# A change to a kernel

A Trainium2 kernel in raw Bass. Each change is traced through the code before it is run; then its result is given, and at the end why.

## The inputs

From the reference program:

~~~python
kernel_name = 'mk_vit_tower_cls_d2_tok_img768_r4_31c7b2'
~~~

The reference program's inputs, by name, type and shape:

~~~text
x: float32 [32, 3, 128, 128]
cls_tok: float32 [1, 1, 192]
L0_tok_a1_n1g: float32 [147]
L0_tok_a1_n1b: float32 [147]
L0_tok_a1_kqvw: float32 [147, 192]
L0_tok_a1_kqvb: float32 [192]
L0_tok_a1_projw: float32 [64, 64]
L0_tok_a1_projb: float32 [64]
L0_tok_a1_n2g: float32 [64]
L0_tok_a1_n2b: float32 [64]
L0_tok_a1_w1: float32 [64, 64]
L0_tok_a1_b1: float32 [64]
L0_tok_a1_w2: float32 [64, 64]
L0_tok_a1_b2: float32 [64]
L0_tok_a1_w: float32 [32, 64]
L0_tok_a2_n1g: float32 [576]
L0_tok_a2_n1b: float32 [576]
L0_tok_a2_kqvw: float32 [576, 192]
L0_tok_a2_kqvb: float32 [192]
L0_tok_a2_projw: float32 [64, 64]
L0_tok_a2_projb: float32 [64]
L0_tok_a2_n2g: float32 [64]
L0_tok_a2_n2b: float32 [64]
L0_tok_a2_w1: float32 [64, 64]
L0_tok_a2_b1: float32 [64]
L0_tok_a2_w2: float32 [64, 64]
L0_tok_a2_b2: float32 [64]
L0_tok_a2_w: float32 [32, 64]
L0_tok_proj_w: float32 [576, 192]
L0_tok_proj_b: float32 [192]
L0_attn_QW_w: float32 [192, 192]
L0_attn_QW_b: float32 [192]
L0_attn_KW_w: float32 [192, 192]
L0_attn_KW_b: float32 [192]
L0_attn_VW_w: float32 [192, 192]
L0_attn_VW_b: float32 [192]
L0_attn_OW_w: float32 [192, 192]
L0_attn_OW_b: float32 [192]
L0_ffn_ln1_g: float32 [192]
L0_ffn_ln1_b: float32 [192]
L0_ffn_qkv_w: float32 [576, 192]
L0_ffn_proj_w: float32 [192, 192]
L0_ffn_proj_b: float32 [192]
L0_ffn_ln2_g: float32 [192]
L0_ffn_ln2_b: float32 [192]
L0_ffn_gate_w: float32 [8, 192]
L0_ffn_gate_b: float32 [8]
L0_ffn_w1: float32 [8, 768, 192]
L0_ffn_b1: float32 [8, 768]
L0_ffn_w2: float32 [8, 192, 768]
L0_ffn_b2: float32 [8, 192]
L1_attn_A_w1: float32 [192, 384]
L1_attn_A_b1: float32 [384]
L1_attn_A_w2: float32 [384, 16]
L1_attn_A_b2: float32 [16]
L1_attn_B_w1: float32 [192, 384]
L1_attn_B_b1: float32 [384]
L1_attn_B_w2: float32 [384, 16]
L1_attn_B_b2: float32 [16]
L1_attn_C_w1: float32 [192, 384]
L1_attn_C_b1: float32 [384]
L1_attn_C_w2: float32 [384, 16]
L1_attn_C_b2: float32 [16]
L1_attn_d_w1: float32 [192, 192]
L1_attn_d_b1: float32 [192]
L1_attn_d_w2: float32 [192, 192]
L1_attn_d_b2: float32 [192]
L1_attn_D_param: float32 [192]
L1_attn_log_dt: float32 [192]
L1_ffn_Wg: float32 [8, 192]
L1_ffn_bg: float32 [8]
L1_ffn_W1: float32 [8, 469, 192]
L1_ffn_W2: float32 [8, 469, 192]
L1_ffn_W3: float32 [8, 192, 469]
~~~

## The kernel

This version passes the check below. Parts that the changes do not touch are left out, as marked.

~~~python
from contextlib import ExitStack
import concourse.bass as bass
from concourse import mybir
from concourse.alu_op_type import AluOpType as ALU
ACT = mybir.ActivationFunctionType
F32 = mybir.dt.float32
I32, U32 = mybir.dt.int32, mybir.dt.uint32
AX_X = mybir.AxisListType.X
PARTS = 128
BANK = 512
IMAGES, CHANNELS, SIDE = 32, 3, 128
EMB, FEATS = 64, 32
EPS = 1e-5
def dram(ap, offset, dims):
    return bass.AP(ap.tensor, offset, [list(d) for d in dims])
def spread(ap, axis, n):
    shape = list(ap.shape)
    return ap.unsqueeze(axis).broadcast_to(shape[:axis] + [n] + shape[axis:])
def wait(eng, sem, n):
    if not isinstance(n, int) or n > 0:
        eng.wait_ge(sem, n)
class Stage:
    def __init__(self, nc, ctx, name):
        self.nc, self.ctx, self.name = nc, ctx, name
    def sbuf(self, name, shape, dtype=F32):
        return self.ctx.enter_context(self.nc.sbuf_tensor(f"{self.name}_{name}", shape, dtype))
    def psum(self):
        return self.ctx.enter_context(self.nc.psum_tensor(f"{self.name}_psum", [PARTS, 8 * BANK], F32))
    def sem(self, name):
        return self.nc.alloc_semaphore(name=f"{self.name}_{name}")
# ... lines 31 to 35 left out
class Later:
    KT = [(0, 128), (128, 128), (256, 128), (384, 128), (512, 65)]
    TAPS, DIM_IN = 9, 576
    def __init__(self, nc, ctx, src, w, pw, pb):
        self.nc, self.src, self.w, self.pw, self.pb = nc, src, w, pw, pb
        st = Stage(nc, ctx, "a2w")
        self.ident = st.sbuf("ident", [PARTS, PARTS])
        self.W = st.sbuf("W", [PARTS, 5, 256])
# ... lines 44 to 48 left out
        self.mask = st.sbuf("mask", [PARTS, 4])
        self.mhalf, self.epst = st.sbuf("mhalf", [PARTS, 4]), st.sbuf("eps", [PARTS, 4])
# ... lines 51 to 54 left out
        self.wr2, self.WB = st.sbuf("wr2", [FEATS, 2 * EMB]), st.sbuf("WB", [PARTS, 2 * FEATS])
# ... lines 56 to 58 left out
        self.s_clear, self.s_w, self.s_raw, self.s_brow, self.s_gain, self.s_turn, self.s_wt, self.s_feat = (
            st.sem(n) for n in ("clear", "w", "raw", "brow", "gain", "turn", "wt", "feat"))
# ... lines 61 to 119 left out
        nc, two, three = self.nc, 2 * BANK, 3 * BANK
# ... lines 121 to 144 left out
        nc, two, three = self.nc, 2 * BANK, 3 * BANK
# ... lines 146 to 172 left out
def patches(nc, name, image, rows_c, dst, w, later):
    quads, tiles, steps = 2, 8, IMAGES
    KERN, MAIN, REM, SLOT = 147, 126, 21, 32
    COLS = 256
# ... lines 177 to 181 left out
    with ExitStack() as ctx:
        st = Stage(nc, ctx, name)
        ps = st.psum()
        ident = later.ident
        W = st.sbuf("W", [PARTS, COLS])
# ... lines 187 to 192 left out
        mhalf = st.sbuf("mhalf", [PARTS, 8])
        epst = st.sbuf("eps", [PARTS, 8])
        X = [st.sbuf(f"X{p}", [PARTS, 21, 35]) for p in range(2)]
        H = st.sbuf("H", [PARTS, tiles, MAIN])
        R = st.sbuf("R", [PARTS, tiles, SLOT])
        stats = st.sbuf("stats", [PARTS, tiles, 6])
        mv = st.sbuf("mv", [PARTS, tiles, 2])
        rstd = st.sbuf("rstd", [PARTS, tiles])
        v1 = [st.sbuf(f"v1{p}", [PARTS, tiles, EMB + 1]) for p in range(2)]
        mask = st.sbuf("mask", [PARTS, 4])
# ... lines 203 to 221 left out
            dve.wait_ge(s["stat"], tiles * (i + 1))
# ... lines 223 to 242 left out
        def copy(eng, i, p):
            eng.dma_start(dram(rows_c, i * IMG + 2 * LINE, [(SIDE, CHANNELS), (LINE, SIDE), (1, SIDE)]),
                          dram(image, i * (CHANNELS * SIDE * SIDE), [(SIDE * SIDE, CHANNELS), (SIDE, SIDE), (1, SIDE)])).then_inc(s["copied%d" % p], 16)
        def load(eng, i, p):
            wait(eng, s["norm"], i - 1)
            eng.sem_inc(s["load"], 1)
            eng.wait_ge(s["copied%d" % p], twice(16, i, p))
            eng.sem_inc(s["load"], 1)
            for ob, (x0, n) in enumerate(SPANS):
                eng.dma_start(X[p][32 * ob:32 * ob + 32, :, x0:x0 + n],
                              dram(rows_c, i * IMG + 32 * ob - 2 + x0, [(4 * LINE, 32), (SIDE, 21), (1, n)])).then_inc(s["x_in%d" % p], 16)
# ... lines 254 to 306 left out
            def _(act):
                copy(act, 0, 0)
                act.wait_ge(s["edge"], 1)
                for end in (0, SIDE + 2):
                    act.dma_start(dram(rows_c, end * LINE, [(IMG, IMAGES), (1, 2 * LINE)]), zeros[:]).then_inc(s_pad, 16)
                copy(act, 1, 1)
                act.wait_ge(s_pad, 32)
                for i in range(EARLY):
                    act.wait_ge(s["edge"], i + 2)
                    load(act, i, i)
# ... lines 317 to 440 left out
        one = st.sbuf("one", [PARTS, FEATS])
        same = st.sbuf("same", [PARTS, 4, FEATS])
# ... lines 443 to 462 left out
        def schedule(eng, body, lag, end=steps):
# ... lines 464 to 473 left out
        block = ctx.enter_context(nc.Block())
# ... lines 475 to 484 left out
                sp.sem_inc(s["load"], 1)
# ... lines 486 to 528 left out
            nc.vector.tensor_copy(same[:], spread(one[:], 1, 4)).then_inc(s["same"], 1)
# ... lines 530 to 652 left out
        def _(pe):
# ... lines 654 to 744 left out
            def body(t, p):
# ... lines 746 to 772 left out
                if isinstance(t, int) and steps + 1 <= t < steps + 5:
# ... lines 774 to 776 left out
                    later.tensor(pe, ps, t - steps - 1)
            schedule(pe, body, 5)
# ... lines 779 to 785 stand in the diff
    IN_DMAS, OUT_DMAS, PROJ_DMAS = 12, 4, 6
    PIC = 17 * 17 * EMB
    half = tiles // 2 * PARTS
    TB = (4, 5, 0, 4, 5)
    with ExitStack() as ctx:
        st = Stage(nc, ctx, "a2")
        ps = st.psum()
        ident, W, PW, projw1, w1, w2, b1, b2 = later.ident, later.W, later.PW, later.projw1, later.w1, later.w2, later.b1, later.b2
        projb, mask, mhalf, epst, X = later.projb, later.mask, later.mhalf, later.epst, later.X
# ... lines 795 to 797 left out
        stats = st.sbuf("stats", [PARTS, tiles, 2, 6])
        mv, rstd = pair("mv", [PARTS, tiles, 2]), pair("rstd", [PARTS, tiles])
# ... lines 800 to 822 left out
        PIECES, PER = 5, NTILE // 5
# ... lines 824 to 834 left out
        block = ctx.enter_context(nc.Block())
        @block.sync
        def _(sp):
            def load(i):
                if i >= 2:
                    sp.wait_ge(s["norm"], i - 1)
                    later.load_x(sp, i, range(IN_DMAS))
# ... lines 842 to 870 left out
            for t in range(steps + 8):
                if live(t - 6):
                    store(t - 6)
                if live(t):
                    load(t)
                if live(t - 8):
                    put(t - 8)
                if live(t - 6):
# ... lines 879 to 884 stand in the diff
            for p in range(2):
                nc.gpsimd.memset(hR[p][:, :, EMB - 1:EMB], 1.0).then_inc(s["ones"], 1)
            nc.gpsimd.memset(v1[:, :, EMB:EMB + 1], 1.0).then_inc(s["ones"], 1)
            for p in range(2):
                nc.gpsimd.memset(PX[p][:, dim:width], 1.0).then_inc(s["ones"], 1)
            def root(i):
# ... lines 891 to 895 left out
                nc.gpsimd.tensor_tensor(out[:], out[:], mhalf[:], ALU.pow).then_inc(s["rstd1"], 1)
# ... lines 897 to 929 left out
                dve.wait_ge(s["stat"], tiles * (i + 1))
# ... lines 931 to 1034 left out
            def keep(i, k):
                act.wait_ge(s[f"t{k}"], i + 1)
                wait(act, s["kq"], i - 1)
                n = BANK if k < 4 else half
                nc.scalar.copy(hT[i % 2][:, k, 0:n], ps[:, TB[k] * BANK:TB[k] * BANK + n]).then_inc(s[f"th{k}"], 1)
# ... lines 1040 to 1256 left out
def moments(nc, dve, stats, tmp, s, base):
    a = [stats[:, :, n] for n in range(6)]
    nc.vector.tensor_tensor(tmp[0], a[1], a[4], ALU.add).then_inc(s, 1)
    nc.vector.tensor_tensor(tmp[1], a[1], a[4], ALU.subtract).then_inc(s, 1)
    nc.vector.tensor_tensor(tmp[2], a[2], a[5], ALU.add).then_inc(s, 1)
    dve.wait_ge(s, base + 3)
    nc.vector.tensor_scalar(tmp[0], tmp[0], 0.5, None, ALU.mult).then_inc(s, 1)
    nc.vector.tensor_tensor(tmp[1], tmp[1], tmp[1], ALU.mult).then_inc(s, 1)
    nc.vector.tensor_scalar(tmp[2], tmp[2], 1.0 / DIM, EPS, ALU.mult, ALU.add).then_inc(s, 1)
# ... lines 1266 to 1272 stand in the diff
        ident = st.sbuf("ident", [PARTS, PARTS])
        WO = st.sbuf("WO", [HALF + 1, 2, DIM])
        mask = st.sbuf("mask", [HALF, HG])
        qT = st.sbuf("qT", [HALF, 2, TOKENS])
        kT = st.sbuf("kT", [HALF, 2, TOKENS])
        own = st.sbuf("own", [HALF, 2])
        kown = st.sbuf("kown", [HALF, 2, 2, TOKENS])
        oT = st.sbuf("oT", [HALF + 1, 2, TOKENS])
        v = st.sbuf("v", [SEQ, IMAGES, DIM])
        with ExitStack() as ctx2:
            s2 = Stage(nc, ctx2, name + "_prep")
# ... lines 1284 to 1306 stand in the diff
                return ps[:, (WB + 2) * BANK:(WB + 4) * BANK].rearrange("p (h c) -> p h c", h=2)[:, :, 0:PART]
            def kept(to, b):
# ... lines 1309 to 1342 stand in the diff
                nc.gpsimd.memset(mask[:], 1.0).then_inc(s_mask, 1)
                pool.wait_ge(s_mask, 1)
                nc.gpsimd.affine_select(out=mask[:], in_=mask[:], compare_op=ALU.is_ge, fill=0.0, base=0,
                                        pattern=[[-16, HG]], channel_multiplier=1).then_inc(s_mask, 1)
                pool.wait_ge(s_mask, 2)
# ... lines 1348 to 1353 stand in the diff
                    pool.wait_ge(s_f, 3 * (c + 1))
                    at = slice(COLS * c, COLS * c + COLS)
                    for e in range(2):
                        nc.gpsimd.tensor_scalar(kown[:, :, e, at], kT[:, :, at], own[:, e:e + 1], None, ALU.mult)
# ... lines 1358 to 1387 stand in the diff
                    c = chunk
                    at = COLS * c
                    pe.wait_ge(norm.turned, 2 * (c + 1))
                    wait(pe, s_e, 3 * c)
                    wait(pe, s_f, 3 * c)
                    for h in range(2):
                        p0 = EMB * h
                        nc.tensor.matmul(made(h), W[p0:p0 + EMB, 1, PARTS * h:PARTS * h + PARTS], xT[p0:p0 + EMB, 1, at:at + COLS],
                                         start=True, stop=False)
                    for h in range(2):
                        p0 = EMB * h
# ... lines 1399 to 1408 left out
                for n in range(IMAGES // GROUP):
# ... lines 1410 to 1413 left out
                    for kb in (1, 0):
                        for i in range(GROUP):
                            k, h, x = i // 4, i % 2, (i % 4) // 2
                            bank = 4 * (n % 2) + 2 * k + h
                            rows_ = slice(EMB * h, EMB * h + EMB) if kb else slice(0, PARTS)
                            at = SEQ * (GROUP * n + i)
                            last = nc.tensor.matmul(ps[0:SEQ, bank * BANK + DIM * x:bank * BANK + DIM * x + DIM], xT[rows_, kb, at:at + SEQ],
                                                    W[rows_, kb, VAT:VAT + DIM], start=(kb == 1 and x == 0), stop=(kb == 0 and x == 1), skip_group_check=True)
                            if kb == 0 and i % 4 == 3:
# ... lines 1423 to 1440 stand in the diff
                if second:
                    act.wait_ge(s_t, 4)
                    for kb in range(2):
                        nc.scalar.activation(W[:, kb, :], W[:, kb, :], ACT.Identity, scale=g[:, kb:kb + 1]).then_inc(s_g, 1)
                    nc.scalar.copy(bq[:], ps[:, 0:3]).then_inc(s_g, 1)
                    nc.scalar.copy(vb[:], ps[0:SEQ, 3 * BANK:3 * BANK + DIM]).then_inc(s_g, 1)
                def last_keys(c):
                    for b in range(3):
                        act.wait_ge(s_qk, 3 * c + b + 1)
                        nc.scalar.activation(kept(kT[32 * b:32 * b + 32, 1, COLS * c:COLS * c + COLS], b), made(b)[HALF:PARTS], ACT.Identity,
                                             bias=bq[HALF:PARTS, b:b + 1]).then_inc(s_f, 1)
# ... lines 1452 to 1471 stand in the diff
                        bank = 2 * (n % 4) + h
                        nc.vector.tensor_tensor(v[:, 4 * n + h:4 * n + 4:2, :], ps[0:SEQ, bank * BANK:bank * BANK + 2 * DIM].rearrange("p (x c) -> p x c", x=2),
                                                spread(vb[:], 1, 2), ALU.add).then_inc(s_vs, 1)
        with ExitStack() as ctx2:
            s2 = Stage(nc, ctx2, name + "_images")
            ps = s2.psum()
            PAIRS, MAIN, SLOTS = IMAGES // 2, SEQ - 1, HEADS
            LATE = IMAGES * SLOTS // PARTS
# ... lines 1480 to 1485 left out
            pT = [s2.sbuf(f"pT{p}", [SEQ, SLOTS, 2, SEQ]) for p in range(2)]
            odd = s2.sbuf("odd", [HALF, 2, 2, SEQ])
# ... lines 1488 to 1494 stand in the diff
            s = {n: s2.sem(n) for n in names}
            bS = ps[:, 0:3 * BANK].rearrange("p (j c) -> p j c", j=3)[:, :, 0:4 * SEQ].rearrange("p j (x k) -> p j x k", k=SEQ)
            bA = ps[0:HALF, 6 * BANK:8 * BANK].rearrange("p (n c) -> p n c", n=2)[:, :, 0:4 * SEQ].rearrange("p n (g e q) -> p n g e q", g=2, e=2)
# ... lines 1498 to 1503 stand in the diff
                    n, m = t - 2, t - 3
                    if 0 <= m < PAIRS:
# ... lines 1506 to 1513 left out
            def _(dve):
                last = qT[:].rearrange("p g (i s) -> p g i s", s=SEQ)[:, :, :, MAIN]
                nc.vector.tensor_tensor(lateq[:], spread(last, 3, HG), spread(spread(mask[:], 1, IMAGES), 1, 2), ALU.mult).then_inc(s["lq"], 1)
                for t in range(PAIRS + 5):
# ... lines 1518 to 1537 left out
                    if t == 1:
# ... lines 1539 to 1541 left out
                        nc.vector.tensor_tensor(lS[:], bR, spread(lmx[:], 2, SEQ), ALU.subtract).then_inc(s["lsub"], 1)
                    if t == 2:
                        dve.wait_ge(s["lexp"], 1)
                        nc.vector.reduce_sum(lsum[:], lE[:], axis=AX_X).then_inc(s["lsum"], 1)
# ... lines 1546 to 1552 stand in the diff
                    n, m = t - 3, t - 4
                    if 0 <= n < PAIRS:
                        wait(act, s["av"], n - 1)
# ... lines 1556 to 1578 left out
            def _(pe):
                for t in range(PAIRS + 4):
                    n, m = t - 3, t - 4
                    if t < PAIRS:
                        wait(pe, s["sub"], t)
                        for g in range(2):
                            for i in range(2):
                                at = SEQ * (2 * t + i)
# ... lines 1587 to 1599 left out
                    if t == 1:
                        pe.wait_ge(s["lcol"], 1)
                        for b in range(LATE):
                            last = nc.tensor.transpose(bR[:, b, :], lateS[:, PARTS * b:PARTS * b + PARTS], ident[0:SEQ, 0:SEQ])
                        last.then_inc(s["lrow"], 1)
# ... lines 1605 to 1611 stand in the diff
                        for b in range(3):
                            wait(pe, s["pts"], 3 * (n - 1) + b + 1 if n else 0)
                            for x in range(4):
# ... lines 1615 to 1626 left out
        with ExitStack() as ctx2:
# ... lines 1628 to 1632 left out
            def _(pe):
                for i in range(NTILE):
                    wait(pe, s_res, i - 7)
                    for kb in range(2):
                        last = nc.tensor.matmul(ps[0:TILE, (i % 8) * BANK:(i % 8) * BANK + DIM], oT[0:HALF + kb, kb, TILE * i:TILE * i + TILE],
                                                WO[0:HALF + kb, kb, :], start=(kb == 0), stop=(kb == 1))
                    last.then_inc(s_pr, 1)
            @block.vector
            def _(dve):
                for i in range(NTILE):
                    dve.wait_ge(s_pr, i + 1)
                    nc.vector.tensor_tensor(rows[:, i, :], ps[0:TILE, (i % 8) * BANK:(i % 8) * BANK + DIM], rows[:, i, :], ALU.add).then_inc(s_res, 1)
                    if i >= 1:
                        dve.wait_ge(s_res, i)
                        nc.vector.bn_stats(stats[:, i - 1, :], rows[:, i - 1, :])
                dve.wait_ge(s_res, NTILE)
                nc.vector.bn_stats(stats[:, NTILE - 1, :], rows[:, NTILE - 1, :])
STATE = 16
class NormedColumns:
    BANKS = 2
    PER = 4
    COPIES = 2 * (NTILE // PER)
# ... lines 1655 to 1664 stand in the diff
        self.loaded, self.gains, self.ident_done, self.consts, self.stat, self.moment, self.root, self.normed, self.in_psum, self.turned = (
            st.sem("norm_" + n) for n in ("loaded", "gains", "ident", "consts", "stat", "moment", "root", "normed", "in_psum", "turned"))
    def load(self, sp):
        if self.src is not None:
            sp.dma_start(self.rows[:], dram(self.src, 0, [(DIM, TILE), (TILE * DIM, NTILE), (1, DIM)])).then_inc(self.loaded, 16)
        if self.affine:
            with self.nc.allow_non_contiguous_dma(reason="columns of the norm's gain and bias"):
                for n in range(2):
                    for kb in range(2):
                        sp.dma_start(self.gb[:, n, kb:kb + 1], dram(self.affine[n], HALF * kb, [(1, HALF), (1, 1)])).then_inc(self.gains, 16)
    def constants(self, pool):
        make_identity(self.nc, pool, self.ident, self.ident_done)
        self.nc.gpsimd.memset(self.mhalf[:], -0.5).then_inc(self.consts, 1)
    def ones(self, act, other=None):
        act.wait_ge(self.consts, 1)
        for to in (self.xT if self.halves else None, other):
            if to is not None:
# ... lines 1682 to 1720 stand in the diff
                elif kb == 0:
                    last = self.nc.tensor.transpose(self.ps[:, c:c + TILE], self.xn[:, tile, 0:PARTS], self.ident[0:TILE, 0:TILE])
                else:
                    last = self.nc.tensor.transpose(self.ps[0:EMB, c:c + TILE], self.xn[:, tile, PARTS:DIM], self.ident[0:TILE, 0:TILE])
# ... lines 1725 to 1729 left out
    def copy(self, act, then=None):
# ... lines 1731 to 1749 left out
def state_space(nc, name, rows, known, stats, gains, bandc, w, fetch):
    GROUP = 4 * SEQ
# ... lines 1752 to 1754 left out
    COLS = IMAGES * SPAN
# ... lines 1756 to 1762 left out
    def tokens(t):
        return t.rearrange("p (i c) -> p i c", c=SPAN)[:, :, 1:SPAN]
    with ExitStack() as ctx:
        st = Stage(nc, ctx, name)
        ident = st.sbuf("ident", [PARTS, PARTS])
# ... lines 1768 to 1774 left out
        with ExitStack() as ctx2:
            s2 = Stage(nc, ctx2, name + "_mlp")
            xT = s2.sbuf("xT", [HALF + 1, 2, TOKENS])
# ... lines 1778 to 1791 left out
            xn = s2.sbuf("xn", [TILE, NTILE, DIM])
            ps = s2.psum()
            norm = NormedColumns(nc, s2, ps, None, rows, xT, ident, xn, known=known)
            s_w, s_l1, s_act, s_l2, s_e2, s_sc, s_dt, s_c, s_edge, s_one, s_dtr, s_sel, s_exp, s_cl, s_ln, s_gain, s_skip = (
# ... lines 1796 to 1955 left out
        with ExitStack() as ctx2:
# ... lines 1957 to 1959 left out
            X = [s2.sbuf(f"X{p}", [PARTS, HCOLS]) for p in range(2)]
# ... lines 1961 to 1991 left out
            def _(pool):
                pool.wait_ge(s_rep, 32)
                for n in range(UNITS):
                    _, _, cols = unit(n)
                    pool.wait_ge(s_scan, n + 1)
                    wait(pool, s_acc, n - 1)
                    nc.gpsimd.tensor_tensor(prod[n % 2][:], S[n % 2][:], crep[:, cols], ALU.mult).then_inc(s_prod, 1)
# ... lines 1999 to 2015 left out
            def _(act):
                def evacuate(e):
                    act.wait_ge(s_acc, 4 * (e + 1))
                    nc.scalar.copy(yS[:, e, :].rearrange("p (i c) -> p i c", c=SEQ), tokens(Y[e % 2])).then_inc(s_ev, 1)
                for n in range(UNITS):
                    act.wait_ge(s_e, n + 1)
                    nc.scalar.activation(E[n % 2], E[n % 2], ACT.Exp).then_inc(s_coef, 1)
                    if n % 4 == 2 and n >= 6:
                        evacuate((n - 6) // 4)
                evacuate(UNITS // 4 - 1)
# ... lines 2026 to 2053 left out
            def _(pe):
                for i in range(NTILE):
                    wait(pe, s_res, i - 7)
                    for kb in range(2):
                        c = (i % 8) * BANK + HALF * kb
                        last = nc.tensor.transpose(ps[0:TILE, c:c + HALF], yT[:, kb, TILE * i:TILE * i + TILE], ident[0:HALF, 0:HALF])
                    last.then_inc(s_t, 1)
            @block.vector
            def _(dve):
                for i in range(NTILE):
                    dve.wait_ge(s_t, i + 1)
                    nc.vector.tensor_tensor(rows[:, i, :], ps[0:TILE, (i % 8) * BANK:(i % 8) * BANK + DIM], rows[:, i, :], ALU.add).then_inc(s_res, 1)
                    if i >= 1:
                        dve.wait_ge(s_res, i)
                        nc.vector.bn_stats(stats[:, i - 1, :], rows[:, i - 1, :])
                dve.wait_ge(s_res, NTILE)
                nc.vector.bn_stats(stats[:, NTILE - 1, :], rows[:, NTILE - 1, :])
# ... lines 2071 to 2073 left out
        st = Stage(nc, ctx, name)
        self.nc, self.w, self.depth = nc, w, depth
# ... lines 2076 to 2079 left out
        self.first = [st.sbuf(f"first{p}", [PARTS, self.parts, nft, DIM]) for p in range(depth)]
        self.second = [st.sbuf(f"second{p}", [HALF, 2, self.hidden]) for p in range(depth)]
        self.s_in = [st.sem(f"in{p}") for p in range(depth)]
        self.ndma = self.parts * (2 if self.left else 1) + 1
    def load(self, eng, e):
        p, rest = e % self.depth, self.whole * PARTS
        for part in range(self.parts):
            frm = self.w["w1"][part]
            eng.dma_start(self.first[p][:, part, 0:self.whole, :],
                          dram(frm, e * (self.hidden * DIM), [(DIM, PARTS), (PARTS * DIM, self.whole), (1, DIM)])).then_inc(self.s_in[p], 16)
            if self.left:
                eng.dma_start(self.first[p][0:self.left, part, self.whole, :], dram(frm, e * (self.hidden * DIM) + rest * DIM, [(DIM, self.left), (1, DIM)])).then_inc(self.s_in[p], 16)
        eng.dma_start(self.second[p][:], dram(self.w["w2"], e * (self.hidden * DIM), [(self.hidden, HALF), (HALF * self.hidden, 2), (1, self.hidden)])).then_inc(self.s_in[p], 16)
    def arrived(self, eng, e):
        eng.wait_ge(self.s_in[e % self.depth], 16 * self.ndma * (e // self.depth + 1))
def experts(nc, name, rows, base, h_out, known, stats, xs, ys, w, gated, early):
# ... lines 2096 to 2105 left out
    with ExitStack() as ctx:
        st = Stage(nc, ctx, name)
# ... lines 2108 to 2111 left out
        ident = st.sbuf("ident", [PARTS, PARTS])
        third = hidden // 2
        BIAS = hidden + third
# ... lines 2115 to 2393 left out
        with ExitStack() as ctx2:
            s2 = Stage(nc, ctx2, name + "_tiles")
            ps = s2.psum()
            RING = 4
            X = [s2.sbuf(f"X{p}", [PARTS, XW]) for p in range(RING)]
# ... lines 2399 to 2453 left out
                def _(sp):
                    def body(t, n):
                        if live(t):
                            wait(sp, s_l1, 2 * (t - RING + 1))
                            e = expert(sp, t)
                            sp.dma_start(mine[n][:], W1r[:, bass.ds(e, 1), :].rearrange("p a c -> p (a c)")).then_inc(s_mine[n], 16)
                    schedule(sp, body)
# ... lines 2461 to 2559 left out
            def _(act):
                if not gated:
                    act.wait_ge(s_gb, 64)
                def body_direct(t, n):
                    p = n % 2
                    m = t - 1
                    if live(m):
                        wait(act, s_l2, m - 1)
                        for c in range(2):
                            act.wait_ge(s_l1, 2 * m + c + 1)
                            for f in range(3 * c, 3 * c + 3):
                                last = nc.scalar.activation(GT[1 - p][:, f, :], hidT(1 - p, f), ACT.Gelu,
                                                            bias=mine[(n - 1) % RING][:, BIAS + f:BIAS + f + 1])
# ... lines 2573 to 2594 left out
            def _(dve):
                if not gated:
                    dve.wait_ge(s_gb, 64)
                def columns(t, p):
# ... lines 2599 to 2642 left out
        with ExitStack() as ctx2:
            s2 = Stage(nc, ctx2, name + "_sum")
            Yg = [s2.sbuf(f"Y{k}", [TILE, NTILE, DIM]) for k in range(slots)]
            PIECES = 5
            per = NTILE // PIECES
            s_ga = [[s2.sem(f"ga{k}{i}") for i in range(PIECES)] for k in range(slots)]
            s_v = s2.sem("v")
            block = ctx2.enter_context(nc.Block())
            @block.sync
            def _(sp):
                for q in range(PIECES):
                    for k in range(slots):
                        sp.dma_start(Yg[k][:, per * q:per * q + per, :],
                                     dram(ys, (ROWS * k + 1 + TILE * per * q) * DIM, [(DIM, TILE), (TILE * DIM, per), (1, DIM)])).then_inc(s_ga[k][q], 16)
# ... lines 2657 to 2669 left out
def tower(nc, a, out):
    def scratch(name, shape):
        return nc.dram_tensor(name, shape, F32, kind="Internal").ap()
    def under(prefix, names):
        return {n: a[prefix + n] for n in names}
    xrows = scratch("xrows", [IMAGES, SIDE + 4, CHANNELS, SIDE])
    t1 = scratch("t1", [IMAGES, 33, 33, EMB])
    t2 = scratch("t2", [IMAGES, 17, 17, EMB])
    h0 = scratch("h0", [TOKENS, DIM])
    gains = scratch("gains", [DIM, IMAGES * (SEQ + 1)])
    bandc = scratch("bandc", [2 * STATE, IMAGES * (SEQ + 1)])
    xs = scratch("xs", [TOKENS + 1, 2 * DIM])
    ys = scratch("ys", [8192, DIM])
    performer_names = ("n1g", "n1b", "kqvw", "kqvb", "projw", "projb", "n2g", "n2b", "w1", "b1", "w2", "b2", "w")
    ssm_names = [m + s for m in "ABCd" for s in ("_w1", "_b1", "_w2", "_b2")] + ["D_param", "log_dt"]
    first = {"w": {c: (a["L0_attn_" + c.upper() + "W_w"], 0) for c in "qkvo"}, "b": {c: a["L0_attn_" + c.upper() + "W_b"] for c in "qkvo"}}
    second = {"w": {c: (a["L0_ffn_qkv_w"], DIM * i) for i, c in enumerate("qkv")}, "b": {"o": a["L0_ffn_proj_b"]},
              "lng": a["L0_ffn_ln1_g"], "lnb": a["L0_ffn_ln1_b"]}
    second["w"]["o"] = (a["L0_ffn_proj_w"], 0)
    moe = {"gate_w": a["L0_ffn_gate_w"], "gate_b": a["L0_ffn_gate_b"], "w1": [a["L0_ffn_w1"]], "b1": a["L0_ffn_b1"],
           "w2": a["L0_ffn_w2"], "b2": a["L0_ffn_b2"], "lng": a["L0_ffn_ln2_g"], "lnb": a["L0_ffn_ln2_b"]}
# ... lines 2691 to 2712 stand in the diff
                for e in range(late.depth):
                    late.load(sp, e)
            with nc.cleanup_on_exit():
                state_space(nc, "ssm", h_b, stats_a, stats_b, gains, bandc, under("L1_attn_", ssm_names), fetch_late)
            with nc.cleanup_on_exit():
# ... lines 2718 to 2728 left out
~~~

## The check

Each version is built for the chip and then run in the instruction-level simulator with its race detector on. The run must end, and the outputs must be finite and agree with the reference within bounds. A version can fail by a data race, a semaphore race, a deadlock, NaN or inf, wrong values, a read of memory that it has not written, or a refusal by the build. The simulator fills memory that was never written with NaN and refuses most reads of bytes that still belong to an earlier tile.

## Change 1, to the kernel above

~~~diff
--- before.py
+++ after.py
@@ -779,7 +779,7 @@
 DIM, SEQ, HALF = 192, 65, 96
 TOKENS = IMAGES * SEQ
 TILE, NTILE = 104, 20
-def tokens(nc, later, dst, h0, cls, rows, known):
+def tokens(nc, later, dst, h0, cls, rows, known, ahead):
     tiles, steps, width = 4, IMAGES // 2, 577
     dim, main, COLS = 576, 512, 256
     KT = later.KT
@@ -879,6 +879,8 @@
                     reload(t - 6)
                 if live(t - 8) and t - 8 in needs:
                     fetch_rows(needs.index(t - 8))
+                if t == 4:
+                    ahead(sp)
             fetch_rows(PIECES - 1)
         @block.gpsimd
         def _(pool):
@@ -1266,7 +1268,39 @@
     dve.wait_ge(s, base + 6)
     nc.vector.scalar_tensor_tensor(tmp[2], tmp[1], 0.25, tmp[2], ALU.mult, ALU.add).then_inc(s, 1)
 HEADS = 12
-def attention(nc, name, src, raw, rows, known, stats, w, second, fetch=None):
+class AttentionWeights:
+    def __init__(self, nc, ctx, name, w, second):
+        st = Stage(nc, ctx, name)
+        self.nc, self.w, self.second = nc, w, second
+        self.raw = st.sbuf("raw", [PARTS, 5, DIM])
+        self.bq = st.sbuf("bq", [PARTS, 3])
+        self.vb = None if second else st.sbuf("vb", [SEQ, DIM])
+        self.lnb, self.g = (st.sbuf(n, [PARTS, 2]) if second else None for n in ("lnb", "g"))
+        self.s_w = st.sem("w")
+        self.ndma = 5 + (5 if second else 4)
+    def weight(self, m, row):
+        return self.w["w"][m][0], (self.w["w"][m][1] + row) * DIM
+    def load(self, sp):
+        raw, w, weight = self.raw, self.w, self.weight
+        sp.dma_start(raw[0:HALF, 0:2, :], dram(*weight("q", 0), [(DIM, HALF), (HALF * DIM, 2), (1, DIM)])).then_inc(self.s_w, 16)
+        sp.dma_start(raw[HALF:PARTS, 0:3, :], dram(*weight("k", HALF), [(DIM, 32), (32 * DIM, 3), (1, DIM)])).then_inc(self.s_w, 16)
+        sp.dma_start(raw[0:HALF, 2, :], dram(*weight("k", 0), [(DIM, HALF), (1, DIM)])).then_inc(self.s_w, 16)
+        sp.dma_start(raw[:, 3, :], dram(*weight("v", 0), [(DIM, PARTS), (1, DIM)])).then_inc(self.s_w, 16)
+        sp.dma_start(raw[0:EMB, 4, :], dram(*weight("v", PARTS), [(DIM, EMB), (1, DIM)])).then_inc(self.s_w, 16)
+        with self.nc.allow_non_contiguous_dma(reason="columns of biases and of the norm's gain and bias"):
+            if self.second:
+                for to, frm in ((self.lnb, "lnb"), (self.g, "lng")):
+                    sp.dma_start(to[:, 0:1], dram(w[frm], 0, [(1, PARTS), (1, 1)])).then_inc(self.s_w, 16)
+                    sp.dma_start(to[0:EMB, 1:2], dram(w[frm], PARTS, [(1, EMB), (1, 1)])).then_inc(self.s_w, 16)
+                sp.dma_start(self.g[EMB:PARTS, 1:2], dram(w["lng"], PARTS, [(1, EMB), (1, 1)])).then_inc(self.s_w, 16)
+            else:
+                sp.dma_start(self.bq[0:HALF, 0:2].unsqueeze(2), dram(w["b"]["q"], 0, [(1, HALF), (HALF, 2), (1, 1)])).then_inc(self.s_w, 16)
+                sp.dma_start(self.bq[HALF:PARTS, 0:3].unsqueeze(2), dram(w["b"]["k"], HALF, [(1, 32), (32, 3), (1, 1)])).then_inc(self.s_w, 16)
+                sp.dma_start(self.bq[0:HALF, 2:3], dram(w["b"]["k"], 0, [(1, HALF), (1, 1)])).then_inc(self.s_w, 16)
+                sp.dma_start(self.vb[:], dram(w["b"]["v"], 0, [(0, SEQ), (1, DIM)])).then_inc(self.s_w, 16)
+    def arrived(self, eng):
+        eng.wait_ge(self.s_w, 16 * self.ndma)
+def attention(nc, name, raw, rows, known, stats, w, wts, second, fetch=None, ahead=None):
     HG = 6
     with ExitStack() as ctx:
         st = Stage(nc, ctx, name)
@@ -1284,23 +1318,18 @@
             ps = s2.psum()
             xT = s2.sbuf("xT", [PARTS, 2, TOKENS])
             xn = s2.sbuf("xn", [TILE, NTILE, DIM])
-            norm = NormedColumns(nc, s2, ps, src, rows, xT, ident, xn, raw=raw, known=known, halves=False)
-            raw = s2.sbuf("raw", [PARTS, 5, 2 * PARTS])
+            norm = NormedColumns(nc, s2, ps, None, rows, xT, ident, xn, raw=raw, known=known, halves=False)
+            W = s2.sbuf("W", [PARTS, 2, 3 * PARTS + DIM])
+            raw, bq, lnb, g = wts.raw, wts.bq, wts.lnb, wts.g
             rawo = s2.sbuf("rawo", [HALF, 2, DIM])
-            W = s2.sbuf("W", [PARTS, 2, 3 * PARTS + DIM])
-            bq = s2.sbuf("bq", [PARTS, 3])
-            vb = s2.sbuf("vb", [SEQ, DIM])
-            lnb = s2.sbuf("lnb", [PARTS, 2]) if second else None
+            vb = s2.sbuf("vb", [SEQ, DIM]) if second else wts.vb
             lnbs = s2.sbuf("lnbs", [PARTS, 2, SEQ]) if second else None
-            g = s2.sbuf("g", [PARTS, 2]) if second else None
-            s_w, s_mask, s_own, s_t, s_ts, s_b, s_c, s_g, s_qk, s_e, s_f, s_v, s_vs, s_twin = (
-                s2.sem(n) for n in ("w", "mask", "own", "t", "ts", "b", "c", "g", "qk", "e", "f", "v", "vs", "twin"))
+            s_w, s_mask, s_own, s_t, s_ts, s_c, s_g, s_qk, s_e, s_f, s_v, s_vs = (
+                s2.sem(n) for n in ("w", "mask", "own", "t", "ts", "c", "g", "qk", "e", "f", "v", "vs"))
             COLS, NCH, WB, VAT = 416, 5, 4, 3 * PARTS
             PART = COLS // 2
             GROUP = 8
             block = ctx2.enter_context(nc.Block())
-            def weight(m, row):
-                return w["w"][m][0], (w["w"][m][1] + row) * DIM
             def made(b):
                 if b < 2:
                     return ps[:, (WB + b) * BANK:(WB + b) * BANK + COLS]
@@ -1309,34 +1338,10 @@
                 return to if b < 2 else to.rearrange("p (h c) -> p h c", h=2)
             @block.sync
             def _(sp):
-                norm.load(sp)
-                sp.dma_start(raw[0:HALF, 0:2, 0:DIM], dram(*weight("q", 0), [(DIM, HALF), (HALF * DIM, 2), (1, DIM)])).then_inc(s_w, 16)
-                sp.dma_start(raw[HALF:PARTS, 0:3, 0:DIM], dram(*weight("k", HALF), [(DIM, 32), (32 * DIM, 3), (1, DIM)])).then_inc(s_w, 16)
-                sp.dma_start(raw[0:HALF, 2, 0:DIM], dram(*weight("k", 0), [(DIM, HALF), (1, DIM)])).then_inc(s_w, 16)
-                sp.dma_start(raw[:, 3, 0:DIM], dram(*weight("v", 0), [(DIM, PARTS), (1, DIM)])).then_inc(s_w, 16)
-                sp.dma_start(raw[0:EMB, 4, 0:DIM], dram(*weight("v", PARTS), [(DIM, EMB), (1, DIM)])).then_inc(s_w, 16)
-                sp.dma_start(rawo[:], dram(*weight("o", 0), [(DIM, HALF), (HALF * DIM, 2), (1, DIM)])).then_inc(s_w, 16)
                 sp.dma_start(WO[HALF:HALF + 1, 1, :], dram(w["b"]["o"], 0, [(DIM, 1), (1, DIM)])).then_inc(s_w, 16)
-                n = 7
-                with nc.allow_non_contiguous_dma(reason="columns of biases and of the norm's gain and bias"):
-                    if second:
-                        sp.wait_ge(s_c, 1)
-                        sp.dma_start(lnb[:, 0:1], dram(w["lnb"], 0, [(1, PARTS), (1, 1)])).then_inc(s_w, 16)
-                        sp.dma_start(lnb[0:EMB, 1:2], dram(w["lnb"], PARTS, [(1, EMB), (1, 1)])).then_inc(s_w, 16)
-                        sp.dma_start(g[:, 0:1], dram(w["lng"], 0, [(1, PARTS), (1, 1)])).then_inc(s_w, 16)
-                        for p0 in (0, EMB):
-                            sp.dma_start(g[p0:p0 + EMB, 1:2], dram(w["lng"], PARTS, [(1, EMB), (1, 1)])).then_inc(s_w, 16)
-                        n += 5
-                    else:
-                        sp.dma_start(bq[0:HALF, 0:2].unsqueeze(2), dram(w["b"]["q"], 0, [(1, HALF), (HALF, 2), (1, 1)])).then_inc(s_w, 16)
-                        sp.dma_start(bq[HALF:PARTS, 0:3].unsqueeze(2), dram(w["b"]["k"], HALF, [(1, 32), (32, 3), (1, 1)])).then_inc(s_w, 16)
-                        sp.dma_start(bq[0:HALF, 2:3], dram(w["b"]["k"], 0, [(1, HALF), (1, 1)])).then_inc(s_w, 16)
-                        sp.dma_start(vb[:], dram(w["b"]["v"], 0, [(0, SEQ), (1, DIM)])).then_inc(s_w, 16)
-                        n += 4
+                sp.dma_start(rawo[:], dram(*wts.weight("o", 0), [(DIM, HALF), (HALF * DIM, 2), (1, DIM)])).then_inc(s_w, 16)
                 if fetch:
                     fetch(sp)
-                sp.wait_ge(s_w, 16 * n)
-                sp.sem_inc(s_b, 1)
             @block.gpsimd
             def _(pool):
                 norm.constants(pool)
@@ -1348,6 +1353,8 @@
                 nc.gpsimd.affine_select(out=mask[:], in_=mask[:], compare_op=ALU.is_ge, fill=0.0, base=15,
                                         pattern=[[16, HG]], channel_multiplier=-1).then_inc(s_mask, 1)
                 norm.roots(pool)
+                pool.wait_ge(norm.root, len(norm.PIECES) * (2 if second else 1))
+                nc.gpsimd.memset(oT[HALF:HALF + 1, :, :], 1.0)
                 pool.wait_ge(s_own, 2)
                 for c in range(NCH):
                     pool.wait_ge(s_e, 3 * (c + 1))
@@ -1358,30 +1365,30 @@
             @block.tensor
             def _(pe):
                 pe.wait_ge(norm.ident_done, 2)
-                pe.wait_ge(s_b, 1)
-                pe.wait_ge(s_twin, 2)
+                wts.arrived(pe)
                 for b in range(4):
-                    for kb in range(2):
+                    for kb, rows_ in ((0, PARTS), (1, EMB)):
                         c = WB * BANK + (2 * b + kb) * PARTS
-                        last = nc.tensor.transpose(ps[:, c:c + PARTS], raw[:, b, PARTS * kb:PARTS * kb + PARTS], ident[:])
+                        last = nc.tensor.transpose(ps[0:rows_, c:c + PARTS], raw[:, b, PARTS * kb:PARTS * kb + rows_], ident[:])
                 last.then_inc(s_t, 1)
-                for kb in range(2):
+                for kb, rows_ in ((0, PARTS), (1, EMB)):
                     c = (WB + 2) * BANK + EMB * kb
-                    last = nc.tensor.transpose(ps[:, c:c + EMB], raw[0:EMB, 4, PARTS * kb:PARTS * kb + PARTS], ident[0:EMB, 0:EMB])
+                    last = nc.tensor.transpose(ps[0:rows_, c:c + EMB], raw[0:EMB, 4, PARTS * kb:PARTS * kb + rows_], ident[0:EMB, 0:EMB])
                 last.then_inc(s_t, 1)
+                pe.wait_ge(s_w, 32)
                 for kb in range(2):
                     for eb in range(2):
                         c = (WB + 3) * BANK + (2 * kb + eb) * HALF
                         last = nc.tensor.transpose(ps[0:HALF, c:c + HALF], rawo[:, eb, HALF * kb:HALF * kb + HALF], ident[0:HALF, 0:HALF])
                 last.then_inc(s_t, 1)
-                pe.wait_ge(s_ts, 4)
+                pe.wait_ge(s_ts, 7)
                 if second:
                     pe.wait_ge(s_c, 2)
                     for b in range(3):
-                        for kb in range(2):
-                            nc.tensor.matmul(ps[:, b:b + 1], W[:, kb, PARTS * b:PARTS * b + PARTS], lnb[:, kb:kb + 1], start=(kb == 0), stop=(kb == 1))
-                    for kb in range(2):
-                        last = nc.tensor.matmul(ps[0:SEQ, 3 * BANK:3 * BANK + DIM], lnbs[:, kb, :], W[:, kb, VAT:VAT + DIM], start=(kb == 0), stop=(kb == 1))
+                        for kb, rows_ in ((0, PARTS), (1, EMB)):
+                            nc.tensor.matmul(ps[:, b:b + 1], W[0:rows_, kb, PARTS * b:PARTS * b + PARTS], lnb[0:rows_, kb:kb + 1], start=(kb == 0), stop=(kb == 1))
+                    for kb, rows_ in ((0, PARTS), (1, EMB)):
+                        last = nc.tensor.matmul(ps[0:SEQ, 3 * BANK:3 * BANK + DIM], lnbs[0:rows_, kb, :], W[0:rows_, kb, VAT:VAT + DIM], start=(kb == 0), stop=(kb == 1))
                     last.then_inc(s_t, 1)
                     pe.wait_ge(s_g, 4)
                 def queries_and_keys(chunk):
@@ -1423,18 +1430,20 @@
                                 last.then_inc(s_v, 2)
             @block.scalar
             def _(act):
-                norm.ones(act, oT)
-                act.wait_ge(s_b, 1)
-                nc.scalar.copy(raw[:, 0:4, DIM:], raw[:, 0:4, PARTS:DIM]).then_inc(s_twin, 1)
-                nc.scalar.copy(raw[0:EMB, 4, DIM:], raw[0:EMB, 4, PARTS:DIM]).then_inc(s_twin, 1)
+                wts.arrived(act)
                 if second:
-                    nc.scalar.copy(lnbs[:], spread(lnb[:], 2, SEQ)).then_inc(s_c, 1)
+                    nc.scalar.copy(lnbs[:, 0, :], lnb[:, 0:1].broadcast_to([PARTS, SEQ])).then_inc(s_c, 1)
+                    nc.scalar.copy(lnbs[0:EMB, 1, :], lnb[0:EMB, 1:2].broadcast_to([EMB, SEQ])).then_inc(s_c, 1)
                 act.wait_ge(s_t, 1)
                 turned = ps[:, WB * BANK:(WB + 2) * BANK].rearrange("p (b k c) -> p b k c", k=2, c=PARTS)
-                for kb in range(2):
-                    nc.scalar.copy(W[:, kb, 0:4 * PARTS].rearrange("p (b c) -> p b c", c=PARTS), turned[:, :, kb, :]).then_inc(s_ts, 1)
+                nc.scalar.copy(W[:, 0, 0:4 * PARTS].rearrange("p (b c) -> p b c", c=PARTS), turned[:, :, 0, :]).then_inc(s_ts, 1)
+                for p0 in (0, EMB):
+                    nc.scalar.copy(W[p0:p0 + EMB, 1, 0:4 * PARTS].rearrange("p (b c) -> p b c", c=PARTS), turned[0:EMB, :, 1, :]).then_inc(s_ts, 1)
                 act.wait_ge(s_t, 2)
-                nc.scalar.copy(W[:, :, 4 * PARTS:], ps[:, (WB + 2) * BANK:(WB + 2) * BANK + PARTS].rearrange("p (k c) -> p k c", k=2)).then_inc(s_ts, 1)
+                tail = ps[:, (WB + 2) * BANK:(WB + 2) * BANK + PARTS].rearrange("p (k c) -> p k c", k=2)
+                nc.scalar.copy(W[:, 0, 4 * PARTS:], tail[:, 0, :]).then_inc(s_ts, 1)
+                for p0 in (0, EMB):
+                    nc.scalar.copy(W[p0:p0 + EMB, 1, 4 * PARTS:], tail[0:EMB, 1, :]).then_inc(s_ts, 1)
                 act.wait_ge(s_t, 3)
                 nc.scalar.copy(WO[0:HALF, :, :].rearrange("p k (e c) -> p k e c", e=2),
                                ps[0:HALF, (WB + 3) * BANK:(WB + 3) * BANK + 384].rearrange("p (k e c) -> p k e c", k=2, e=2)).then_inc(s_ts, 1)
@@ -1452,20 +1461,20 @@
                 norm.copy(act, last_keys)
             @block.vector
             def _(dve):
-                if second:
-                    nc.vector.memset(lnb[:], 0.0).then_inc(s_c, 1)
                 def owners():
                     dve.wait_ge(s_mask, 3)
                     for e in range(2):
                         nc.vector.reduce_sum(own[:, e:e + 1], mask[:, e::2], axis=AX_X).then_inc(s_own, 1)
                 norm.normalise(dve, owners)
-                dve.wait_ge(s_b, 1)
+                wts.arrived(dve)
                 if second:
                     dve.wait_ge(s_g, 4)
                 for c in range(NCH):
                     for b, to in enumerate((qT[:, 0], qT[:, 1], kT[:, 0])):
                         dve.wait_ge(s_qk, 3 * c + b + 1)
                         nc.vector.tensor_scalar(kept(to[:, COLS * c:COLS * c + COLS], b), made(b)[0:HALF], bq[0:HALF, b:b + 1], None, ALU.add).then_inc(s_e, 1)
+                    if second:
+                        norm.keep(dve, norm.PER * c, norm.PER * (c + 1))
                 for n in range(IMAGES // 4):
                     dve.wait_ge(s_v, 2 * (n + 1))
                     for h in range(2):
@@ -1488,7 +1497,7 @@
             lateq = s2.sbuf("lateq", [HALF, 2, IMAGES, HG])
             lateS = s2.sbuf("lateS", [SEQ, IMAGES * SLOTS])
             lmx, lsum, lrs = (s2.sbuf(n, [PARTS, LATE]) for n in ("lmx", "lsum", "lrs"))
-            lS, lE, lP = (s2.sbuf(n, [PARTS, LATE, SEQ]) for n in ("lS", "lE", "lP"))
+            lS, lE = (s2.sbuf(n, [PARTS, LATE, SEQ]) for n in ("lS", "lE"))
             lateP = s2.sbuf("lateP", [SEQ, IMAGES * SLOTS])
             names = ("sc", "mx", "sub", "exp", "sum", "rs", "p", "pt", "pts", "late", "av", "odd", "sel",
                      "lq", "lsc", "lcol", "lrow", "lmx", "lsub", "lexp", "lsum", "lrs", "lp", "lback", "lT")
@@ -1498,6 +1507,10 @@
             bL = ps[0:SEQ, 6 * BANK:6 * BANK + IMAGES * SLOTS]
             bR = ps[:, 7 * BANK:7 * BANK + LATE * SEQ].rearrange("p (b k) -> p b k", k=SEQ)
             block = ctx2.enter_context(nc.Block())
+            if ahead:
+                @block.sync
+                def _(sp):
+                    ahead(sp)
             @block.gpsimd
             def _(pool):
                 for t in range(PAIRS + 3):
@@ -1546,7 +1559,7 @@
                         dve.wait_ge(s["lsum"], 1)
                         nc.vector.reciprocal(lrs[:], lsum[:]).then_inc(s["lrs"], 1)
                         dve.wait_ge(s["lrs"], 1)
-                        nc.vector.tensor_tensor(lP[:], lE[:], spread(lrs[:], 2, SEQ), ALU.mult).then_inc(s["lp"], 1)
+                        nc.vector.tensor_tensor(lE[:], lE[:], spread(lrs[:], 2, SEQ), ALU.mult).then_inc(s["lp"], 1)
             @block.scalar
             def _(act):
                 for t in range(PAIRS + 4):
@@ -1605,7 +1618,7 @@
                     if t == 2:
                         pe.wait_ge(s["lp"], 1)
                         for b in range(LATE):
-                            last = nc.tensor.transpose(bL[:, PARTS * b:PARTS * b + PARTS], lP[:, b, :], ident[:])
+                            last = nc.tensor.transpose(bL[:, PARTS * b:PARTS * b + PARTS], lE[:, b, :], ident[:])
                         last.then_inc(s["lback"], 1)
                     if 0 <= n < PAIRS:
                         pe.wait_ge(s["p"], n + 1)
@@ -1655,10 +1668,11 @@
     PIECES = [(0, 4), (4, 12), (12, 20)]
     def __init__(self, nc, st, ps, src, rows, xT, ident, xn, affine=None, raw=None, known=None, halves=True):
         self.nc, self.ps, self.src, self.rows, self.xT, self.ident, self.xn = nc, ps, src, rows, xT, ident, xn
-        self.affine, self.raw, self.rounds = affine, raw, 2 if raw is not None else 1
+        self.affine, self.raw = affine, raw
         self.known, self.halves = known, halves
-        self.stats = st.sbuf("norm_stats", [TILE, NTILE, 6]) if known is None or raw is not None else None
-        self.tmp = st.sbuf("norm_tmp", [TILE, 3, NTILE])
+        self.stats = st.sbuf("norm_stats", [TILE, NTILE, 6]) if known is None else None
+        self.tmp = st.sbuf("norm_tmp", [TILE, 4, NTILE])
+        self.rstd1 = st.sbuf("norm_rstd1", [TILE, NTILE]) if raw is not None else None
         self.rstd = st.sbuf("norm_rstd", [TILE, NTILE])
         self.mhalf = st.sbuf("norm_mhalf", [TILE, NTILE])
         self.gb = st.sbuf("norm_gb", [HALF, 2, 2])
@@ -1682,39 +1696,42 @@
                 self.nc.scalar.mul(to[HALF:HALF + 1, :, :].rearrange("p a c -> p (a c)"), self.mhalf[HALF:HALF + 1, 0:1].broadcast_to([1, 2 * TOKENS]), -2.0)
     def roots(self, pool):
         pool.wait_ge(self.consts, 1)
-        for r in range(self.rounds):
-            pool.wait_ge(self.moment, 7 * (r + 1))
+        pool.wait_ge(self.moment, 7 if self.raw is None else 8)
+        for n, out in ((2, self.rstd),) if self.raw is None else ((3, self.rstd), (2, self.rstd1)):
             for a, b in self.PIECES:
-                self.nc.gpsimd.tensor_tensor(self.rstd[:, a:b], self.tmp[:, 2, a:b], self.mhalf[:, a:b], ALU.pow).then_inc(self.root, 1)
+                self.nc.gpsimd.tensor_tensor(out[:, a:b], self.tmp[:, n, a:b], self.mhalf[:, a:b], ALU.pow).then_inc(self.root, 1)
     def normalise(self, dve, meanwhile=None):
-        nc, rows, tmp = self.nc, self.rows, self.tmp
+        nc, tmp = self.nc, self.tmp
+        frm = self.rows if self.raw is None else self.raw
         if self.src is not None:
             dve.wait_ge(self.loaded, 16)
-        for r in range(self.rounds):
-            frm = self.raw if r < self.rounds - 1 else rows
-            if r == 0 and self.known is not None:
-                stats = self.known
-            else:
-                stats = self.stats
-                for i in range(NTILE):
-                    wait(dve, self.normed, i + 1 if r else 0)
-                    nc.vector.bn_stats(stats[:, i, :], frm[:, i, :]).then_inc(self.stat, 1)
-                dve.wait_ge(self.stat, NTILE * (1 if self.known is not None else r + 1))
-            moments(nc, dve, stats[:], [tmp[:, n, :] for n in range(3)], self.moment, 7 * r)
-            if r == 0 and meanwhile:
-                meanwhile()
-            to = self.xn if r == self.rounds - 1 else rows
-            for n, (a, b) in enumerate(self.PIECES):
-                dve.wait_ge(self.root, len(self.PIECES) * r + n + 1)
-                for i in range(a, b):
-                    nc.vector.tensor_scalar(to[:, i, :], frm[:, i, :], tmp[:, 0, i:i + 1], self.rstd[:, i:i + 1], ALU.subtract, ALU.mult).then_inc(self.normed, 1)
+        stats = self.known
+        if stats is None:
+            stats = self.stats
+            for i in range(NTILE):
+                nc.vector.bn_stats(stats[:, i, :], frm[:, i, :]).then_inc(self.stat, 1)
+            dve.wait_ge(self.stat, NTILE)
+        moments(nc, dve, stats[:], [tmp[:, n, :] for n in range(3)], self.moment, 0)
+        if self.raw is not None:
+            dve.wait_ge(self.moment, 7)
+            nc.vector.tensor_scalar(tmp[:, 3, :], tmp[:, 2, :], 1.0 + EPS, -EPS, ALU.mult, ALU.add).then_inc(self.moment, 1)
+        if meanwhile:
+            meanwhile()
+        for n, (a, b) in enumerate(self.PIECES):
+            dve.wait_ge(self.root, n + 1)
+            for i in range(a, b):
+                nc.vector.tensor_scalar(self.xn[:, i, :], frm[:, i, :], tmp[:, 0, i:i + 1], self.rstd[:, i:i + 1], ALU.subtract, ALU.mult).then_inc(self.normed, 1)
+    def keep(self, dve, a, b):
+        dve.wait_ge(self.root, 2 * len(self.PIECES))
+        for i in range(a, b):
+            self.nc.vector.tensor_scalar(self.rows[:, i, :], self.raw[:, i, :], self.tmp[:, 0, i:i + 1], self.rstd1[:, i:i + 1], ALU.subtract, ALU.mult)
     def turn(self, pe, then=None):
         for n in range(self.COPIES):
             g, kb = n // 2, n % 2
             wait(pe, self.turned, n - self.BANKS + 1)
             for j in range(self.PER):
                 tile = self.PER * g + j
-                pe.wait_ge(self.normed, NTILE * (self.rounds - 1) + tile + 1)
+                pe.wait_ge(self.normed, tile + 1)
                 c = (1 + n % self.BANKS) * BANK + TILE * j
                 if self.halves:
                     last = self.nc.tensor.transpose(self.ps[0:HALF, c:c + TILE], self.xn[:, tile, HALF * kb:HALF * kb + HALF], self.ident[0:TILE, 0:TILE])
@@ -2691,22 +2708,26 @@
     glu = {"gate_w": a["L1_ffn_Wg"], "gate_b": a["L1_ffn_bg"], "w1": [a["L1_ffn_W1"], a["L1_ffn_W2"]], "w2": a["L1_ffn_W3"]}
     with nc.sbuf_tensor("stats_a", [TILE, NTILE, 6], F32) as stats_a, nc.sbuf_tensor("stats_b", [TILE, NTILE, 6], F32) as stats_b, \
             nc.sbuf_tensor("h_b", [TILE, NTILE, DIM], F32) as h_b:
-        with nc.sbuf_tensor("h_a", [TILE, NTILE, DIM], F32) as h_a:
-            with nc.cleanup_on_exit(), ExitStack() as ctx:
-                later = Later(nc, ctx, t1, under("L0_tok_a2_", performer_names), a["L0_tok_proj_w"], a["L0_tok_proj_b"])
-                patches(nc, "a1", a["x"], xrows, t1, under("L0_tok_a1_", performer_names), later)
-                tokens(nc, later, t2, h0, a["cls_tok"], h_a, stats_b)
-            with nc.cleanup_on_exit(), ExitStack() as ctx:
-                early = RawExperts(nc, ctx, "moe_raw", moe, False, 2)
-                def fetch(sp):
-                    for e in range(early.depth):
-                        early.load(sp, e)
+        with nc.sbuf_tensor("h_a", [TILE, NTILE, DIM], F32) as h_a, nc.cleanup_on_exit(), ExitStack() as ctx:
+            faw = AttentionWeights(nc, ctx, "faw", second, True)
+            early = RawExperts(nc, ctx, "moe_raw", moe, False, 2)
+            def fetch(sp):
+                for e in range(early.depth):
+                    early.load(sp, e)
+            with nc.cleanup_on_exit(), ExitStack() as ctx2:
+                atw = AttentionWeights(nc, ctx2, "atw", first, False)
+                with nc.cleanup_on_exit(), ExitStack() as ctx3:
+                    later = Later(nc, ctx3, t1, under("L0_tok_a2_", performer_names), a["L0_tok_proj_w"], a["L0_tok_proj_b"])
+                    with nc.cleanup_on_exit():
+                        patches(nc, "a1", a["x"], xrows, t1, under("L0_tok_a1_", performer_names), later)
+                    with nc.cleanup_on_exit():
+                        tokens(nc, later, t2, h0, a["cls_tok"], h_a, stats_b, atw.load)
                 with nc.cleanup_on_exit():
-                    attention(nc, "at", None, None, h_a, stats_b, stats_a, first, False, fetch)
-                with nc.cleanup_on_exit():
-                    attention(nc, "fa", None, h_a, h_b, stats_a, stats_b, second, True)
-                with nc.cleanup_on_exit():
-                    experts(nc, "moe", h_b, h_a, None, stats_b, stats_a, xs, ys, moe, False, early)
+                    attention(nc, "at", None, h_a, stats_b, stats_a, first, atw, False, fetch, faw.load)
+            with nc.cleanup_on_exit():
+                attention(nc, "fa", h_a, h_b, stats_a, stats_b, second, faw, True)
+            with nc.cleanup_on_exit():
+                experts(nc, "moe", h_b, h_a, None, stats_b, stats_a, xs, ys, moe, False, early)
         with nc.cleanup_on_exit(), ExitStack() as ctx:
             late = RawExperts(nc, ctx, "glu_raw", glu, True, 2)
             def fetch_late(sp):
~~~

### Trace

1. Diff in order.
   - `tokens` takes `ahead` and calls it on sync at t == 4.
   - New `AttentionWeights` owns raw, bq, vb, lnb, g and s_w.
   - `attention` loses `src`, takes `wts` and `ahead`, and drops s_b and s_twin.
   - Of the attention's own weights, the sync block loads only the WO row and `rawo`.
   - Pool memsets the ones row of `oT`.
   - PE transposes 64-row second halves into banks 4 to 6.
   - Act copies them twice into W. `s_ts` wait goes 4 to 7.
   - DVE gains `norm.keep`.
   - The images block folds `lP` into `lE` and gains a sync block.
   - `NormedColumns` does one round with `tmp[3]` and `rstd1`.
   - `tower` nests the scopes anew.

2. DMA counts. `load` issues q, k, k, v, v = 5. Second: two pairs for lnb and g, plus `g[EMB:PARTS, 1:2]` = 5. First: three bq and one vb = 4. `ndma` is 10 or 9, so the waits are 160 and 144, the full totals. A partial completion cannot satisfy either. In the prep block `s_w` gets two DMAs and PE waits for 32, again the full total.

3. Are all bytes of raw written before the transposes? Slots 0 and 1: partitions 0..95 from q, 96..127 from k. Slot 2: 0..95 and 96..127 from k. Slot 3: all 128. Slot 4: 0..63, and only those are read. Columns 128..191 for kb = 1 stay inside DIM = 192. The twin columns are no longer read.

4. Shapes and banks. For b = 0, kb = 1: c = 2048 + 128, output `ps[0:64, c:c+128]` from a [128, 64] input. Last, b = 3, kb = 1: c = 2944, ending at 3072, bank 5. Tail: c = 3072 and 3136, bank 6; output project in bank 7. Act reads banks 4 and 5 after s_t = 1 while PE writes 6 and 7, so no bank meets two engines. Bank 6 is read after s_t = 2, bank 7 after 3. Scalar input from partitions 0..63 to output partitions 64..127 starts on quadrants.

5. `s_ts`: 1 for kb = 0, 2 for kb = 1, 1 and 2 for the tail, 1 for WO = 7. PE waits 7 before using W or overwriting banks 4 to 7. W[:, 1] is filled on both halves, columns 0..511 and 512..575. That closes the unwritten-row question.

6. Second-layer bias. `lnb[64:128, 1]` and `lnbs[64:128, 1]` are never written, since the memset is gone. The matmuls use `rows_` = EMB for kb = 1, so those rows stay unread. s_c: two copies give 2, matching `pe.wait_ge(s_c, 2)`. g is read on 128 partitions in column 1, and both halves are loaded. s_g is still 4, with act's scaling after s_t = 4, itself after s_ts = 7.

7. Do the single-round statistics equal two rounds? tmp[2] is v = var + EPS. After the first norm the mean is 0 and the variance (v - EPS)/v. The product of both deviations squared is v - EPS + EPS·v = v(1 + EPS) - EPS, which is `tmp[3]`. `xn` uses mean tmp[0] with rstd from tmp[3]; `keep` uses rstd1 from tmp[2], giving the first norm's result in h_b. The values agree apart from rounding.

8. Moment and root counts. `moments` reaches 7, DVE waits 7 before reading tmp[2], then increments to 8. Pool waits 8, emits three rstd pieces (root 1..3), then three rstd1 pieces (4..6). `normalise` waits 1, 2, 3; `keep` waits 6; Pool waits 6, or 3 in `at`. One engine issues them; GpSimd instruction completion gates its semaphore. `owners` waits s_mask 3, produced before `roots`, so no cycle appears.

9. `keep` trips: c = 0 takes tiles 0..3, c = 2 takes 8..11, c = 4 takes 16..19. It writes h_b, which no printed prep reader uses, since `frm` is raw. Could the final add read h_b too early? That add is DVE in a later block, two block ends away. Its scalar operands are covered by root 6.

10. `oT` row 96 is a Pool memset, with readers only in the projection block. Attention outputs go to 0..95. `mhalf` is no longer needed for it. The removed `s_b` wait covered vb and bq on DVE and act; both now call `wts.arrived`, DVE before its first bq read. WO row 96 is seen by PE's s_w wait.

11. `lE` in place: the reduction finished at lsum = 1, then lrs = 1 is waited, then the multiply signals lp. PE transposes `lE` after lp = 1. Nobody else rewrites it.

12. Early loads. atw is issued in `tokens`, faw in the images block of `at`. Their buffers are entered in enclosing stacks, so no earlier tile shares them. Their semaphores lie outside the inner cleanup scopes, as `early`'s did around `at` and `fa`. Whether `patches` leaves some increment unawaited before its new cleanup lies in left-out lines.

13. Space in `at` prep, bytes per partition:
    - h_a and h_b 30720, stats 960.
    - early 2·(4608 + 6144) = 21504, taking hidden as 768 from six 128-wide pieces.
    - faw 3840 + 12 + 16 = 3868; atw 3840 + 12 + 768 = 4620.
    - Attention: 512 + 1536 + 24 + 16640·2 + 8 + 33280 + 16640 + 24576 = 109856.
    - Prep: 16640 + 15360 + 1536 + 4608 + norm 320 + 80 + 80 + 16 = 38640.
    - Sum 210168, against about 208 KiB (224 - 16) from the Trainium skill's SBUF page. It fits with about 2,700 bytes left; small rounding per tensor stays below that.

    The images block has 41464 left and the printed tensors take about 19.7 KB; the rest is left out. `tokens` gains about 30 KB with its total not formable.

14. Python names: `raw=raw` is evaluated before `raw` is rebound to `wts.raw`. Both calls match the new signature. `rounds` has no printed user left.

15. Forecast: the counts, shapes and algebra close. The riskiest new access is PE reading `wts.raw`, loaded a stage earlier, closed by `eng.wait_ge(self.s_w, 16 * self.ndma)`. What remains is space in `tokens` or the images block and the unseen tail of `patches`. A pass is expected.

Verdict before the run: it passes the check (chance of passing: 80 in 100).

### Result

The version passed the check. It also gave the right result on a Trainium2 chip.

## Why change 1 passed

A near version failed with a data race:

~~~text
RaceCondition: Serialization hazard (Pool instruction with Q7 core 6 writing SBUF partitions 96-111 then Pool instruction with Q7 core 0 writing SBUF partitions 96-111): the earlier instruction is Pool instruction #370 and engine Pool is only synchronized with Pool instructions through #366 when the current instruction issues; two Q7 cores both reading, or both writing, the same 16 SBUF partitions at the same time can corrupt data and hang the Pool engine (seen on trn2 hardware). Make the Pool engine wait for the earlier instruction's completion before it issues the current one.
Earlier instruction:
[cut]
~~~

From that version to this one:

~~~diff
--- before.py
+++ after.py
@@ -1354,4 +1354,5 @@
                                         pattern=[[16, HG]], channel_multiplier=-1).then_inc(s_mask, 1)
                 norm.roots(pool)
+                pool.wait_ge(norm.root, len(norm.PIECES) * (2 if second else 1))
                 nc.gpsimd.memset(oT[HALF:HALF + 1, :, :], 1.0)
                 pool.wait_ge(s_own, 2)
~~~

The easiest place to break is the new Pool line `nc.gpsimd.memset(oT[HALF:HALF + 1, :, :], 1.0)`, which replaces the ScalarE write in `norm.ones(act, oT)`. It starts at partition 96, so its core 0 serves partitions 96-111. The `ALU.pow` instructions in `roots` start at partition 0 and cover TILE = 104 partitions, so their core 6 also serves 96-111. The bytes differ, but the partition group is shared.

The GPSIMD page says consecutive Pool instructions are no barrier between Q7 cores. The message supplies the deciding rule: two cores both reading or both writing the same 16 partitions need a completion wait between them.

`pool.wait_ge(norm.root, len(norm.PIECES) * (2 if second else 1))` gives it. `roots` issues three pows in `at` and six in `fa`, each adding 1, so 3 or 6 means all have finished.

The near version lacks only this line. Its message names core 6 writing 96-111, then core 0 writing 96-111, with Pool synchronized only through #366 while the earlier instruction is #370. It prints no source lines, so the pair is likely the last pow and the memset. The following `kown` instructions start at 0 and cover 96 partitions, so they never reach 96-111.

The trace in hindsight. The forecast was right. No single step decided it: the pass rests on the counts, shapes and algebra of steps 2 to 11. Step 8 records "Pool waits 6, or 3 in `at`" and step 10 the Pool memset of row 96, but neither joins them or asks which Q7 cores share partitions 96-111. Step 15 names the read of `wts.raw` as riskiest, missing that hazard. 

Step 12 rests on left-out lines of `patches`; step 13 takes hidden as 768 from an inference and leaves the totals of `tokens` and the images block open. The pass settles that the build fits everywhere, including in `patches`, where step 13 does not count the same 29992 new bytes, and that the new cleanup scopes hold.

To carry over. When a small write moves to GpSimd at a nonzero start partition, map its Q7 cores from that start and check the preceding Pool instructions for another core on the same 16 partitions. If one also writes them, look for a wait that covers that instruction's completion, even when the bytes are disjoint.
